# A change to a kernel

A Trainium2 kernel in raw Bass. Each change is traced through the code before it is run; then its result is given, and at the end why.

## The inputs

From the reference program:

~~~python
kernel_name = 'mk_cond_resid_d2_seqx_r2_8d4c5d'
~~~

The reference program's inputs, by name, type and shape:

~~~text
x: float32 [8, 1024, 512]
itok_BxS_0_999: int32 [8, 1024]
itok_BxS_0_4: int32 [8, 1024]
cond_512: float32 [8, 256]
cond_64: float32 [8, 64]
fside_Bx32_0: float32 [8, 32]
mask_BxS_ik0: int32 [8, 1024]
L0_cond_pw_g: float32 [500, 512]
L0_cond_pw_b: float32 [500, 512]
L0_cond_cp_g: float32 [5, 512]
L0_cond_cp_b: float32 [5, 512]
L0_cond_tm_g: float32 [5, 512]
L0_cond_tm_b: float32 [5, 512]
L0_cond_ms_g: float32 [3, 512]
L0_cond_ms_b: float32 [3, 512]
L0_cond_mem_W1: float32 [256, 512]
L0_cond_mem_b1: float32 [512]
L0_cond_mem_W2: float32 [512, 512]
L0_cond_mem_b2: float32 [512]
L0_cond_mem_g: float32 [512]
L0_cond_mem_be: float32 [512]
L0_cond_noi_W1: float32 [64, 512]
L0_cond_noi_b1: float32 [512]
L0_cond_noi_W2: float32 [512, 512]
L0_cond_noi_b2: float32 [512]
L0_cond_noi_g: float32 [512]
L0_cond_noi_be: float32 [512]
L0_cond_res_W1: float32 [32, 512]
L0_cond_res_b1: float32 [512]
L0_cond_res_W2: float32 [512, 512]
L0_cond_res_b2: float32 [512]
L0_cond_res_g: float32 [512]
L0_cond_res_be: float32 [512]
L0_cond_int_W1: float32 [3072, 512]
L0_cond_int_b1: float32 [512]
L0_cond_int_W2: float32 [512, 512]
L0_cond_int_b2: float32 [512]
L0_cond_int_g: float32 [512]
L0_cond_int_be: float32 [512]
L0_cond_aw: float32 [6]
L1_cond_weight: float32 [512, 512]
L1_cond_bias: float32 [512]
L1_cond_affine_w: float32 [512, 256]
L1_cond_affine_b: float32 [512]
~~~

## The kernel

This version passes the check below. Parts that the changes do not touch are left out, as marked.

~~~python
from contextlib import ExitStack
import concourse.bass as bass
from concourse import mybir
F32 = mybir.dt.float32
F32R = mybir.dt.float32r
I32 = mybir.dt.int32
U16 = mybir.dt.uint16
ALU = mybir.AluOpType
ACT = mybir.ActivationFunctionType
AX = mybir.AxisListType
P = 128
D = 512
C = D // P
BATCH, SEQ = 8, 1024
TOKENS = BATCH * SEQ
TILES = TOKENS // P
GROUP = 512
TPG = GROUP // P
GROUPS = TOKENS // GROUP
# ... lines 20 to 25 stand in the diff
GAIN = 1.0 / 16.0
MAGIC = 1597463007.0
COL_G, COL_BE, COL_B2, COL_BIAS, COL_AFFB, COL_B1 = range(6)
GBUF, GCBUF = 3, 1
def bank_uses():
    uses = [("rows", 0)] + [("gt", 0, c) for c in range(4)] + [("gs", 0, c) for c in range(3)]
    uses += [("h", 0, 0), ("gs", 0, 3), ("h", 0, 1), ("mlp_h",), ("h", 0, 2), ("h", 0, 3)]
    uses += [("mlp_c",), ("batch",), ("dsum",), ("rows", 1), ("dcoef",)] + [("gt", 1, c) for c in range(3)]
    for i in range(1, GROUPS):
        uses += [("gt", i, 3), ("gs", i, 0), ("gs", i, 1), ("var", i - 1), ("gs", i, 2), ("gs", i, 3)]
        if i + 1 < GROUPS:
            uses += [("rows", i + 1)] + [("gt", i + 1, c) for c in range(3)]
    return uses + [("var", GROUPS - 1), ("root", GROUPS - 1)]
def build(nc, x, x_turned, sel, idx_pw, idx_k, pw_table, cp_table, mlp_x, mem_w1, noi_res_w1, mlp_w2, mlp_rows, row_src,
          tab_src, int_w1, int_w2, cols_in, b2_row, aw, weight_t, affine_t, eye, sel_cmp, out):
    with ExitStack() as ctx:
        def sb(name, shape, dt=F32):
            return ctx.enter_context(nc.sbuf_tensor(name, shape, dt))
        def sem(name):
            return ctx.enter_context(nc.semaphore(name))
        wname = ("t", "s", "h", "x", "w2", "l1")
        rname = ("a", "b", "c")
        with ExitStack() as before:
            def early(name, shape):
                return before.enter_context(nc.sbuf_tensor(name, shape, F32))[:]
            early_hi = {n: early(f"early_hi_{n}", [P, C, D]) for n in wname}
            raw_w = {n: early(f"raw_{n}", [P, C, D]) for n in wname}
            tmp = {r: early(f"tmp_{r}", [P, C, GROUP]) for r in rname}
            sq12 = early("sq12", [P, 2, GROUP])
            whole = {r: early(f"whole_{r}", [P, C, GROUP]) for r in rname}
        w_hi = {n: sb(f"w_hi_{n}", [P, C, D], F32R) for n in wname}
        w_lo = {n: sb(f"w_lo_{n}", [P, C, D], F32R) for n in wname}
        lo = {r: sb(f"lo_{r}", [P, C, GROUP], F32R) for r in rname}
        sum_r = sb("sum_r", [P, 2, GROUP], F32R)
        hi = {r: sb(f"hi_{r}", [P, C, GROUP], F32R) for r in rname}
        xT = sb("xT", [P, 2, C, GROUP])
        xt = sb("xt", [P, 2, D])
        gb = sb("gb", [P, GBUF, 2, D])
        gc = sb("gc", [P, GCBUF, D])
        ug = sb("ug", [P, C, GROUP])
# ... lines 66 to 73 stand in the diff
        pw_ids = sb("pw_ids", [P, TILES], I32)
        k_ids = sb("k_ids", [P, TILES], I32)
        half = sb("half", [P, 1])
        cols = sb("cols", [P, 6, C])
        b2c = sb("b2c", [P, 2, C])
        style = sb("style", [P, C, BATCH])
        dcoef = sb("dcoef", [P, C, BATCH])
        biasc = sb("biasc", [P, C, BATCH])
        stat = sb("stat", [P, 4, 4])
        expand = sb("expand", [P, 4, 3, 4, 8])
        raw6 = sb("raw6", [P, 3, 6])
        mvx = sb("mvx", [P, 4, 2])
        vex = sb("vex", [P, 4, 1])
        mva = sb("mva", [P, 2, 2])
        vea = sb("vea", [P, 2, 1])
        ra = sb("ra", [P, 2, 1])
        soft = sb("soft", [P, 4, 6])
        wsm = soft[:, 3, :]
        ident, fold = eyes[:, 0:P], eyes[:, P:P + QUAD]
        ssum = sb("ssum", [P, C])
        bmv = sb("bmv", [P, 2])
        crow = sb("crow", [P, 4])
        w1_in, m_in = raw_w["x"], (early_hi["w2"], raw_w["w2"], early_hi["x"])
# ... lines 97 to 103 stand in the diff
        mrows = xT[0:TROWS, 1]
        mh = sq0[:]
        mhT = root[:, 0:C * TROWS].rearrange("p (c r) -> p c r", c=C)
        mx = root[:, C * TROWS:GROUP].rearrange("p (c r) -> p c r", c=C)
        sstyle = mx
        small = root[:, 0:2 * C * BATCH].rearrange("p (k c b) -> p k c b", k=2, c=C)
        row_split = sum_r[:].rearrange("p k t -> p (k t)")[:, 0:6 * C * QUAD].rearrange("p (n c r) -> p n c r", n=3, c=C)
# ... lines 111 to 113 left out
        sq = (sq0[:], sq12[:, 0, :], sq12[:, 1, :], sq12[:, 0, :])
        pre = ctx.enter_context(nc.psum_tensor("pre", [P, C, GROUP], F32))
        uy = ctx.enter_context(nc.psum_tensor("uy", [P, 2, GROUP], F32))
        turn = ctx.enter_context(nc.psum_tensor("turn", [P, 2, GROUP], F32))
        ld = {n: sem(f"ld_{n}") for n in (
            "ids", "aw", "mx", "cols", "cmp", "eyes", "x2", "x3", "tab_t", "tab_s", "row", "w1", "mrows", "m0", "m1", "m2",
            "b2", "w_r", "w_m", "w_n", "w_w2", "w_l1", "gc1", "gc2", "gb3")}
        w_loaded = {n: [sem(f"w_loaded_{n}_{k}") for k in range(parts)] for n, parts in (("t", 4), ("s", 2), ("h", 1))}
        xt_loaded = [sem(f"xt_loaded_{u}") for u in range(2)]
        xT_loaded = [[sem(f"xT_loaded_{u}_{c}") for c in range(C)] for u in range(2)]
        sel_loaded = sem("sel_loaded")
        gb_loaded = [sem(f"gb_loaded_{u}") for u in range(GBUF)]
# ... lines 126 to 132 stand in the diff
        mlp1_mm, mlp1_add, mlp_act, mlp_hT = sem("mlp1_mm"), sem("mlp1_add"), sem("mlp_act"), sem("mlp_hT")
        mlp2_mm, c_var, c_rs, c_ready, cT_ready = sem("mlp2_mm"), sem("c_var"), sem("c_rs"), sem("c_ready"), sem("cT_ready")
# ... lines 135 to 142 stand in the diff
        x_var, x_rstd = sem("x_var"), sem("x_rstd")
        e_ready, a1_done, a_done = sem("e_ready"), sem("a1_done"), sem("a_done")
        a_var, a_rstd = sem("a_var"), sem("a_rstd")
        q_done, gate_done, h_hi, h_lo = sem("q_done"), sem("gate_done"), sem("h_hi"), sem("h_lo")
# ... lines 147 to 154 stand in the diff
        x_hi, x_lo, xbe_done, pre_ready = sem("x_hi"), sem("x_lo"), sem("xbe_done"), sem("pre_ready")
        hid_raw, hid_hi, hid_lo = sem("hid_raw"), sem("hid_hi"), sem("hid_lo")
        u_ready, sq_done, y_ready = sem("u_ready"), sem("sq_done"), sem("y_ready")
        x1_raw, x1_hi, x1_lo, y_done = sem("x1_raw"), sem("x1_hi"), sem("x1_lo"), sem("y_done")
        last_rstd, last_scaled = sem("last_rstd"), sem("last_scaled")
        turn_filled, uy_read = sem("turn_filled"), sem("uy_read")
# ... lines 161 to 165 left out
        def filled(eng, *use):
            eng.wait_ge(turn_filled, use_of[use] + 1)
# ... lines 168 to 172 left out
        def y_place(i, o):
            return tmp["b"][:, o, :] if i == GROUPS - 2 else ug[:, o, :]
        def x1_ring(i):
            return "c" if i == GROUPS - 1 else "a"
        def last_read(use):
# ... lines 178 to 182 left out
            if k in ("var", "rows"):
                return (var_read if k == "var" else v_done), use[1] + 1
            return {"mlp_h": (style_ready, 1), "mlp_c": (cT_ready, 3), "batch": (bias_ready, 1),
                    "dsum": (dsum_copied, 1), "dcoef": (dco_in, 1)}[k]
# ... lines 187 to 211 left out
        def turned(t):
            i, j = t // TPG, t % TPG
            place = whole["b"][:, j + 1, :] if j < 2 or (j == 2 and i > 1) else tmp["c"][:, j, :]
# ... lines 215 to 222 left out
        def _(sp):
            def put(name, place, source):
                sp.dma_start(place, source).then_inc(ld[name], 16)
            def square(w):
                return w.rearrange("(c p) d -> p c d", p=P)
            def w1_part(k):
                return square(int_w1[k * D:(k + 1) * D, :])
# ... lines 230 to 237 left out
            def load_xT(i, c):
                if i > 1:
                    sp.wait_ge(out_stored[c], 16 * (i - 1))
                sp.dma_start(xT[:, i % 2, c, :], x_turned[c * P:(c + 1) * P, i * GROUP:(i + 1) * GROUP]).then_inc(
                    xT_loaded[i % 2][c], 16)
            def load_sel(i):
                after(sp, rows_ready, i)
                sp.dma_start(sel_in[:], sel[:, i * GROUP:(i + 1) * GROUP]).then_inc(sel_loaded, 16)
            def store(i, c):
                sp.wait_ge(y_done, i * C + c + 1)
                sp.dma_start(out[c * P:(c + 1) * P, i * GROUP:(i + 1) * GROUP], xT[:, i % 2, c, :]).then_inc(out_stored[c], 16)
# ... lines 249 to 257 left out
            load_xt(1)
            put("x2", x_stage[2], x[2 * P:3 * P, :])
            put("x3", x_stage[3], x[3 * P:4 * P, :])
            load_sel(0)
            load_xT(0, 0)
# ... lines 263 to 269 stand in the diff
            put("w1", w1_in[:, 0:2, :], square(mem_w1))
            put("w1", w1_in[:, 2, :], noi_res_w1)
            put("w1", aff_raw, square(affine_t))
            put("mrows", mrows, mlp_rows)
            put_part("h", 0, 0)
            put("row", row_raw, row_src)
            for m in range(3):
                put(f"m{m}", m_in[m], square(mlp_w2[m]))
            sp.wait_ge(mlp1_mm, 1)
            put("w_r", wr_in, w1_part(4))
            put("b2", b2_in, b2_row.rearrange("(a d) -> a d", a=1).to_broadcast([P, D]))
# ... lines 281 to 283 left out
            put("w_m", wm_in, w1_part(2))
            sp.wait_ge(mlp2_mm, 1)
            put("w_w2", raw_w["w2"], square(int_w2))
            sp.wait_ge(turn_filled, use_of["h", 0, 3] + 1)
            put("w_n", wn_in, w1_part(3))
# ... lines 289 to 293 left out
            put("w_l1", raw_w["l1"], square(weight_t))
# ... lines 295 to 326 left out
            for i in (GROUPS - 2, GROUPS - 1):
                for c in range(C):
                    store(i, c)
            for c in range(C):
                sp.wait_ge(out_stored[c], 16 * GROUPS)
        @block.gpsimd
# ... lines 333 to 338 stand in the diff
                    b = k + (k > 2)
                    if b < TPG:
                        pool.wait_ge(turn_filled, use_of["h", 0, b] + 1)
                    else:
                        turn_landed(pool, b)
# ... lines 344 to 350 left out
            def rstd_x(t):
                if t >= 4:
                    pool.wait_ge(a_done, t - 3)
                pool.wait_ge(x_var, t + 1)
                nc.gpsimd.tensor_tensor(stat[:, t % 4, 0:1], vex[:, t % 4, :], half[:], ALU.pow).then_inc(x_rstd, 1)
# ... lines 356 to 359 left out
            def low_h_weights(c):
                pool.wait_ge(hi_done["h"], c + 1)
                nc.gpsimd.tensor_tensor(w_lo["h"][:, c, :], raw_w["h"][:, c, :], w_hi["h"][:, c, :].bitcast(F32),
                                        ALU.subtract).then_inc(lo_done["h"], 1)
            for t in range(4):
                rstd_x(t)
# ... lines 366 to 381 left out
            nc.gpsimd.tensor_tensor(crow[0:TROWS, 3:4], crow[0:TROWS, 2:3], half[0:TROWS, :], ALU.pow).then_inc(c_rs, 1)
            pool.wait_ge(row_hi_done, 1)
            nc.gpsimd.tensor_tensor(row_lo, row_raw.rearrange("p (n c r) -> p n c r", n=3, c=C), row_hi.bitcast(F32),
                                    ALU.subtract).then_inc(row_lo_done, 1)
# ... lines 386 to 389 left out
            rstd_x(4)
            rstd_x(5)
# ... lines 392 to 395 left out
            rstd_x(6)
            rstd_x(7)
            rstd_a(6)
            for i in range(1, GROUPS):
                f = (i + 1) * TPG
                more = i + 1 < GROUPS
                gather_gb(f - 1)
# ... lines 403 to 412 stand in the diff
                    gather_gc(f + 1)
                    rstd_a(f + 1)
                    gather_gc(f + 2)
                    rstd_x(f + 2)
                    rstd_x(f + 3)
                    rstd_a(f + 2)
            pool.wait_ge(var_read, GROUPS)
            nc.gpsimd.tensor_tensor(last_root, last_var, half[:].to_broadcast([P, TPG]), ALU.pow).then_inc(last_rstd, 1)
        @block.scalar
        def _(act):
            def put(name, place, source):
                act.dma_start(place, source).then_inc(ld[name], 16)
            def high(n, c, scale):
                act.wait_ge(w_loaded[n][c * len(w_loaded[n]) // C], 16)
                nc.scalar.activation(w_hi[n][:, c, :], raw_w[n][:, c, :], ACT.Copy, scale=scale).then_inc(hi_done[n], 1)
            def table_high(n):
                act.wait_ge(ld[f"tab_{n}"], 16)
                nc.scalar.activation(tab[n][:], tab_raw[n], ACT.Copy).then_inc(tab_hi[n], 1)
            def gate(t):
                act.wait_ge(q_done, t + 1)
                act.wait_ge(a_rstd, t + 1)
                nc.scalar.activation(gb_tile(t)[:, 1, :], gb_tile(t)[:, 0, :], ACT.Copy, scale=ra[:, t % 2, :]).then_inc(gate_done, 1)
            def split_t(i, c):
                act.wait_ge(t_raw, i * C + c + 1)
                nc.scalar.activation(hi["a"][:, c, :], tmp["a"][:, c, :], ACT.Copy).then_inc(t_hi, 1)
            def split_s(i, c):
# ... lines 439 to 441 left out
                nc.scalar.activation(hi["b"][:, c, :], tmp["b"][:, c, :], ACT.Copy).then_inc(s_hi, 1)
            def part_halves(t):
                act.wait_ge(gate_done, t + 1)
                nc.scalar.activation(apart(t).rearrange("p (s d) -> p s d", s=2), gb_tile(t)[:, 1, :].bitcast(U16).rearrange("p (d s) -> p s d", s=2),
                                     ACT.Copy).then_inc(halves_apart, 1)
            def join_halves(t):
                turn_landed(act, t)
                act.wait_ge(u_ready, t // TPG * C)
                nc.scalar.activation(whole["c"][:, t % TPG, :].bitcast(U16).rearrange("p (d s) -> p s d", s=2),
                                     turned(t).rearrange("p (s d) -> p s d", s=2), ACT.Copy).then_inc(halves_joined, 1)
            def split_h(i, j):
# ... lines 453 to 457 left out
                nc.scalar.activation(lo["c"][:, j, :], src, ACT.Copy).then_inc(h_hi, 1)
            def split_x(i, c):
                xT_arrived(act, i, c)
                act.wait_ge(s_used, i * C + c + 1)
                nc.scalar.activation(hi["b"][:, c, :], xT[:, i % 2, c, :], ACT.Copy).then_inc(x_hi, 1)
# ... lines 463 to 469 stand in the diff
                nc.scalar.activation(tmp["c"][:, o, :], pre[:, o, :], ACT.Silu, bias=biasc[:, o, i // 2:i // 2 + 1]).then_inc(hid_raw, 1)
                act.wait_ge(hid_raw, i * C + o + 1)
                nc.scalar.activation(hi["c"][:, o, :], tmp["c"][:, o, :], ACT.Copy).then_inc(hid_hi, 1)
            def u_out(i, o):
                act.wait_ge(u_ready, i * C + o + 1)
                if o < 3:
                    after(act, root_ready, i)
                else:
                    act.wait_ge(sq_added, 3 * i + 1)
                nc.scalar.activation(sq[o], uy[:, u_use(i, o) % 2, :], ACT.Square, bias=b2c[:, 0, o:o + 1]).then_inc(sq_done, 1)
                after(act, y_done, min(i - 1, GROUPS - 3) * C + o + 1)
# ... lines 481 to 488 stand in the diff
            def add_be(i, c):
                act.wait_ge(x_lo, i * C + c + 1)
                nc.scalar.activation(xT[:, i % 2, c, :], xT[:, i % 2, c, :], ACT.Identity, bias=cols[:, COL_BE, c:c + 1]).then_inc(xbe_done, 1)
            def split_x1(i, c):
# ... lines 493 to 497 left out
                nc.scalar.activation(hi[x1_ring(i)][:, c, :], xT[:, i % 2, c, :], ACT.Copy, scale=style[:, c, i // 2:i // 2 + 1]).then_inc(x1_hi, 1)
            def y_out(i, o):
# ... lines 500 to 502 left out
                    act.wait_ge(pre_ready, GROUPS * C)
                bank = pre[:, o, :] if i == GROUPS - 1 else uy[:, o % 2, :]
                nc.scalar.activation(y_place(i, o), bank, ACT.Identity, bias=cols[:, COL_BIAS, o:o + 1],
                                     scale=dcoef[:, o, i // 2:i // 2 + 1]).then_inc(uy_read, 1)
# ... lines 507 to 519 stand in the diff
            split_rows(0)
            act.wait_ge(aw_ready, 2)
            high("t", 0, wsm[:, 1:2])
            high("t", 1, wsm[:, 1:2])
# ... lines 524 to 529 stand in the diff
            split_t(0, 3)
            high("s", 0, wsm[:, 5:6])
            split_s(0, 0)
            high("s", 1, wsm[:, 5:6])
            split_s(0, 1)
# ... lines 535 to 537 left out
            nc.scalar.activation(mh[TROWS:P, :], uy[TROWS:P, 0, :], ACT.Copy).then_inc(mlp_act, 1)
# ... lines 539 to 542 left out
            nc.scalar.activation(mh[0:TROWS, :], mh[0:TROWS, :], ACT.Silu).then_inc(mlp_act, 1)
# ... lines 544 to 548 left out
            nc.scalar.activation(raw_w["h"], raw_w["h"], ACT.Copy, scale=wsm[:, 0:1]).then_inc(h_scaled, 1)
# ... lines 550 to 555 left out
            nc.scalar.activation(row_hi, row_raw.rearrange("p (n c r) -> p n c r", n=3, c=C), ACT.Copy).then_inc(row_hi_done, 1)
# ... lines 557 to 563 left out
            nc.scalar.activation(wsum, wr_in, ACT.Copy, scale=wsm[:, 4:5]).then_inc(wr_scaled, 1)
            act.wait_ge(wx_sum, 1)
            nc.scalar.activation(w_hi["x"][:], wsum, ACT.Copy).then_inc(hi_done["x"], 1)
            act.wait_ge(batch_mm, 1)
            nc.scalar.activation(mh[0:TROWS, :], uy[0:TROWS, 0, :], ACT.Copy).then_inc(batch_copied, 1)
# ... lines 569 to 573 left out
            nc.scalar.activation(brow_lo, uy[QUAD:2 * QUAD, 1, :], ACT.Copy).then_inc(low_copied, 1)
# ... lines 575 to 578 left out
            nc.scalar.activation(squares, raw_w["l1"], ACT.Square).then_inc(l1_sq, 1)
# ... lines 580 to 582 left out
            nc.scalar.activation(mh, filled(act, "dsum"), ACT.Copy).then_inc(dsum_copied, 1)
            for c in range(2):
                nc.scalar.activation(w_hi["l1"][:, c, :], raw_w["l1"][:, c, :], ACT.Copy).then_inc(hi_done["l1"], 1)
            hidden(0, 3)
            for c in range(2, C):
                nc.scalar.activation(w_hi["l1"][:, c, :], raw_w["l1"][:, c, :], ACT.Copy).then_inc(hi_done["l1"], 1)
# ... lines 589 to 592 left out
            filled(act, "dcoef")
# ... lines 594 to 601 left out
            for i in range(1, GROUPS):
                n, more = i + 1, i + 1 < GROUPS
# ... lines 604 to 661 left out
                if more:
# ... lines 663 to 678 left out
        def _(dve):
            steps = [0]
            def link(ins):
                steps[0] += 1
                ins.then_inc(step, 1)
                dve.wait_ge(step, steps[0])
            def low(n, c, scale):
                dve.wait_ge(hi_done[n], c + 1)
                nc.vector.scalar_tensor_tensor(out=w_lo[n][:, c, :], in0=raw_w[n][:, c, :], scalar=scale, in1=w_hi[n][:, c, :].bitcast(F32),
                                               op0=ALU.mult, op1=ALU.subtract).then_inc(lo_done[n], 1)
            def low_table(n):
                dve.wait_ge(tab_hi[n], 1)
                q = slice(QUAD, 2 * QUAD)
                nc.vector.tensor_tensor(tab[n][q, :], tab_raw[n][q, :], tab[n][q, :].bitcast(F32), ALU.subtract).then_inc(tab_ready[n], 1)
            def x_moment(t):
                xt_arrived(dve, t)
                link(nc.vector.bn_stats(raw6[:, 0, :], xt_tile(t)))
                link(nc.vector.bn_aggr(mvx[:, t % 4, :], raw6[:, 0, :]))
                nc.vector.tensor_scalar(vex[:, t % 4, :], mvx[:, t % 4, 1:2], EPS, None, ALU.add).then_inc(x_var, 1)
            def expand_stat(t):
                dve.wait_ge(x_rstd, t + 1)
                link(nc.vector.scalar_tensor_tensor(out=stat[:, t % 4, 1:2], in0=mvx[:, t % 4, 0:1], scalar=-1.0, in1=stat[:, t % 4, 0:1],
                                                    op0=ALU.mult, op1=ALU.mult))
                if t >= TPG:
                    dve.wait_ge(turn_filled, use_of["rows", t // TPG - 1] + 1)
                src = stat[:, t % 4, :].unsqueeze(1).unsqueeze(3).to_broadcast([P, 3, 4, 8])
                nc.vector.tensor_copy(expand[:, t % 4], src).then_inc(e_ready, 1)
            def first_norm(t):
# ... lines 707 to 709 left out
                nc.vector.scalar_tensor_tensor(out=g, in0=xt_tile(t), scalar=mvx[:, t % 4, 0:1], in1=g,
                                               op0=ALU.subtract, op1=ALU.mult).then_inc(a1_done, 1)
                dve.wait_ge(a1_done, t + 1)
                nc.vector.scalar_tensor_tensor(out=g, in0=g, scalar=stat[:, t % 4, 0:1], in1=b,
                                               op0=ALU.mult, op1=ALU.add).then_inc(a_done, 1)
                dve.wait_ge(a_done, t + 1)
                link(nc.vector.bn_stats(raw6[:, 1, :], g))
                link(nc.vector.bn_aggr(mva[:, t % 2, :], raw6[:, 1, :]))
                after(dve, a_rstd, t - 1)
                nc.vector.tensor_scalar(vea[:, t % 2, :], mva[:, t % 2, 1:2], EPS, None, ALU.add).then_inc(a_var, 1)
            def second_norm(t):
                gc_arrived(dve, t)
                g = gb_tile(t)[:, 0, :]
                nc.vector.scalar_tensor_tensor(out=g, in0=g, scalar=mva[:, t % 2, 0:1], in1=gc_tile(t),
                                               op0=ALU.subtract, op1=ALU.mult).then_inc(q_done, 1)
            def pick_rows(i):
                bank = filled(dve, "rows", i)
                dve.wait_ge(sel_loaded, 16 * (i + 1))
                nc.vector.scalar_tensor_tensor(out=sel_in[:].bitcast(F32), in0=sel_in[:], scalar=cmp[:, 0:1], in1=bank[0:TROWS, :],
                                               op0=ALU.is_equal, op1=ALU.mult).then_inc(v_done, 1)
            def low_rows(i):
                dve.wait_ge(rows_hi, i + 1)
                q = slice(2 * QUAD, TROWS)
                nc.vector.tensor_tensor(rows[q, :], sel_in[q, :].bitcast(F32), rows[q, :].bitcast(F32), ALU.subtract).then_inc(rows_ready, 1)
            def make_t(i, c):
                bank = filled(dve, "gt", i, c)
                xT_arrived(dve, i, c)
                if i == 0:
                    dve.wait_ge(vmat_ready, 1)
# ... lines 739 to 742 left out
                nc.vector.tensor_tensor(tmp["a"][:, c, :], bank, xT[:, i % 2, c, :], ALU.mult).then_inc(t_raw, 1)
            def low_t(i, c):
                dve.wait_ge(t_hi, i * C + c + 1)
                nc.vector.tensor_tensor(lo["a"][:, c, :], tmp["a"][:, c, :], hi["a"][:, c, :].bitcast(F32), ALU.subtract).then_inc(t_lo, 1)
            def make_s(i, c):
# ... lines 748 to 750 left out
                nc.vector.tensor_tensor(tmp["b"][:, c, :], bank, xT[:, i % 2, c, :], ALU.mult).then_inc(s_raw, 1)
            def low_s(i, c):
                dve.wait_ge(s_hi, i * C + c + 1)
                nc.vector.tensor_tensor(lo["b"][:, c, :], tmp["b"][:, c, :], hi["b"][:, c, :].bitcast(F32), ALU.subtract).then_inc(s_lo, 1)
            def low_h(i, j):
                src = filled(dve, "h", i, j) if i == 0 else whole["c"][:, j, :]
                dve.wait_ge(h_hi, i * TPG + j + 1)
                nc.vector.tensor_tensor(hi["c"][:, j, :], src, lo["c"][:, j, :].bitcast(F32), ALU.subtract).then_inc(h_lo, 1)
            def low_x(i, c):
                dve.wait_ge(x_hi, i * C + c + 1)
                nc.vector.tensor_tensor(lo["b"][:, c, :], xT[:, i % 2, c, :], hi["b"][:, c, :].bitcast(F32), ALU.subtract).then_inc(x_lo, 1)
            def low_hid(i, o):
                dve.wait_ge(hid_hi, i * C + o + 1)
                nc.vector.tensor_tensor(lo["c"][:, o, :], tmp["c"][:, o, :], hi["c"][:, o, :].bitcast(F32), ALU.subtract).then_inc(hid_lo, 1)
            def add_square(i, k):
                dve.wait_ge(sq_done, i * C + k + 1)
                after(dve, sq_added, 3 * i + k - 1)
                if k < 3:
                    nc.vector.tensor_tensor(sq0[:], sq0[:], sq[k], ALU.add).then_inc(sq_added, 1)
# ... lines 770 to 795 stand in the diff
                    dve.wait_ge(root_ready, i + 1)
                    rstd = root[:]
                else:
                    rstd = filled(dve, "root", i)
                link(nc.vector.tensor_tensor(ug[:, c, :], ug[:, c, :], rstd, ALU.mult))
                dve.wait_ge(xbe_done, i * C + c + 1)
                nc.vector.tensor_tensor(xT[:, i % 2, c, :], ug[:, c, :], xT[:, i % 2, c, :], ALU.add).then_inc(x1_raw, 1)
            def low_x1(i, c):
                dve.wait_ge(x1_hi, i * C + c + 1)
                nc.vector.scalar_tensor_tensor(out=lo[x1_ring(i)][:, c, :], in0=xT[:, i % 2, c, :], scalar=style[:, c, i // 2:i // 2 + 1],
                                               in1=hi[x1_ring(i)][:, c, :].bitcast(F32), op0=ALU.mult, op1=ALU.subtract).then_inc(x1_lo, 1)
# ... lines 807 to 815 left out
            def finish(i, o):
                dve.wait_ge(uy_read, y_use(i, o) + 1)
                place = y_place(i, o)
                link(nc.vector.tensor_scalar(place, place, CLAMP, -CLAMP, ALU.min, ALU.max))
                nc.vector.tensor_tensor(xT[:, i % 2, o, :], place, xT[:, i % 2, o, :], ALU.add).then_inc(y_done, 1)
            nc.vector.memset(tmp["a"][:, 0, 0:2], 1.0 / D).then_inc(vmat_set, 1)
            link(nc.vector.memset(stat[:, :, 2:3], 1.0))
            link(nc.vector.memset(stat[:, :, 3:4], 0.0))
            x_moment(0)
            x_moment(1)
            expand_stat(0)
            x_moment(2)
            expand_stat(1)
            dve.wait_ge(ld["aw"], 16)
            link(nc.vector.tensor_reduce(soft[:, 2, 1:2], soft[:, 0, :], AX.X, ALU.max))
            nc.vector.tensor_scalar(soft[:, 2, 0:1], soft[:, 2, 1:2], -1.0, None, ALU.mult).then_inc(aw_max, 1)
            x_moment(3)
            expand_stat(2)
            dve.wait_ge(aw_exp, 1)
            link(nc.vector.tensor_reduce(soft[:, 2, 2:3], soft[:, 1, :], AX.X, ALU.add))
# ... lines 836 to 838 left out
            nc.vector.tensor_scalar(wsm, soft[:, 1, :], soft[:, 2, 3:4], None, ALU.mult).then_inc(aw_ready, 1)
# ... lines 840 to 869 left out
            nc.vector.tensor_tensor(mh[0:TROWS, :], uy[0:TROWS, 0, :], mrows[:, 0, :], ALU.add).then_inc(mlp1_add, 1)
# ... lines 871 to 880 left out
            nc.vector.tensor_copy(mhT, bank[:, :, 0:TROWS]).then_inc(mlp_hT, 1)
            dve.wait_ge(ld["cols"], 16)
            nc.vector.scalar_tensor_tensor(out=style[:], in0=bank[:, :, TROWS:TROWS + BATCH], scalar=GAIN,
                                           in1=cols[:, COL_AFFB, :].unsqueeze(2).to_broadcast([P, C, BATCH]),
                                           op0=ALU.mult, op1=ALU.add).then_inc(style_ready, 1)
# ... lines 886 to 890 left out
            dve.wait_ge(style_ready, 1)
            style4 = style[:].unsqueeze(2).to_broadcast([P, C, 4, BATCH])
            nc.vector.tensor_tensor(sstyle.rearrange("p c (r b) -> p c r b", b=BATCH), style4, style4, ALU.mult).then_inc(style_ready, 1)
            dve.wait_ge(mlp2_mm, 1)
            link(nc.vector.tensor_tensor(mh[0:TROWS, :], uy[0:TROWS, 0, :], mrows[:, 1, :], ALU.add))
            link(nc.vector.bn_stats(raw6[0:TROWS, 2, :], mh[0:TROWS, :]))
            link(nc.vector.bn_aggr(crow[0:TROWS, 0:2], raw6[0:TROWS, 2, :]))
            nc.vector.tensor_scalar(crow[0:TROWS, 2:3], crow[0:TROWS, 1:2], EPS, None, ALU.add).then_inc(c_var, 1)
# ... lines 899 to 901 left out
            link(nc.vector.tensor_scalar(mh[0:TROWS, :], mh[0:TROWS, :], crow[0:TROWS, 0:1], crow[0:TROWS, 3:4], ALU.subtract, ALU.mult))
            link(nc.vector.tensor_tensor(mh[0:TROWS, :], mh[0:TROWS, :], mrows[:, 2, :], ALU.mult))
            nc.vector.tensor_tensor(mh[0:TROWS, :], mh[0:TROWS, :], mrows[:, 3, :], ALU.add).then_inc(c_ready, 1)
            dve.wait_ge(wr_scaled, 1)
            dve.wait_ge(ld["w_m"], 16)
            link(nc.vector.scalar_tensor_tensor(out=wsum.rearrange(flat), in0=wm_in.rearrange(flat), scalar=wsm[:, 2:3],
                                                in1=wsum.rearrange(flat), op0=ALU.mult, op1=ALU.add))
            bank = filled(dve, "mlp_c")
            for m in range(3):
                quad = slice(QUAD * m, QUAD * (m + 1))
                src = bank[:, 0:C * TROWS].rearrange("p (c r) -> p c r", c=C)[:, :, quad]
                nc.vector.tensor_scalar(mhT[:, :, quad], src, wsm[:, 2 + m:3 + m], None, ALU.mult).then_inc(cT_ready, 1)
            x_moment(4)
            dve.wait_ge(ld["w_n"], 16)
            nc.vector.scalar_tensor_tensor(out=wsum.rearrange(flat), in0=wn_in.rearrange(flat), scalar=wsm[:, 3:4],
                                           in1=wsum.rearrange(flat), op0=ALU.mult, op1=ALU.add).then_inc(wx_sum, 1)
            dve.wait_ge(ld["w_w2"], 16)
            link(nc.vector.tensor_reduce(ssum[:], raw_w["w2"], AX.X, ALU.add))
            nc.vector.tensor_scalar(ssum[:], ssum[:], -1.0 / D, None, ALU.mult).then_inc(w2_mean, 1)
            x_moment(5)
# ... lines 922 to 925 left out
            nc.vector.tensor_tensor(w_lo["x"][:].rearrange(flat), wsum.rearrange(flat), w_hi["x"][:].bitcast(F32).rearrange(flat),
                                    ALU.subtract).then_inc(lo_done["x"], 1)
# ... lines 928 to 931 left out
            link(nc.vector.tensor_tensor(brow, uy[0:QUAD, 1, :], brow_lo, ALU.add))
            link(nc.vector.tensor_copy(tab["b"][0:QUAD, :], brow))
            link(nc.vector.tensor_copy(tab["b"][2 * QUAD:TROWS, :], brow))
            nc.vector.tensor_tensor(tab["b"][QUAD:2 * QUAD, :], brow, tab["b"][0:QUAD, :].bitcast(F32), ALU.subtract).then_inc(tab_ready["b"], 1)
            bank = filled(dve, "batch")
            nc.vector.tensor_tensor(biasc[:], bank[:, 0:C * QUAD].rearrange("p (c r) -> p c r", c=C)[:, :, 0:BATCH],
                                    cols[:, COL_B1, :].unsqueeze(2).to_broadcast([P, C, BATCH]), ALU.add).then_inc(bias_ready, 1)
            first_norm(5)
            second_norm(5)
            x_moment(6)
            x_moment(7)
            expand_stat(6)
            for c in range(C):
                dve.wait_ge(hi_done["w2"], c + 1)
                nc.vector.scalar_tensor_tensor(out=w_lo["w2"][:, c, :], in0=raw_w["w2"][:, c, :], scalar=ssum[:, c:c + 1],
                                               in1=w_hi["w2"][:, c, :].bitcast(F32), op0=ALU.add, op1=ALU.subtract).then_inc(lo_done["w2"], 1)
            expand_stat(7)
            dve.wait_ge(ld["b2"], 16)
            link(nc.vector.bn_stats(raw6[:, 2, :], b2_in))
            link(nc.vector.bn_aggr(bmv[:], raw6[:, 2, :]))
            link(nc.vector.tensor_scalar(b2c[:, 0, :], cols[:, COL_B2, :], bmv[:, 0:1], None, ALU.subtract))
            nc.vector.tensor_tensor(b2c[:, 1, :], b2c[:, 0, :], cols[:, COL_G, :], ALU.mult).then_inc(b2_ready, 1)
# ... lines 954 to 959 left out
            bank = filled(dve, "dcoef")
            nc.vector.tensor_scalar(small[:, 1], bank[:, 0:C * QUAD].rearrange("p (c r) -> p c r", c=C)[:, :, 0:BATCH], DEMOD_EPS, None,
                                    ALU.add).then_inc(dco_in, 1)
# ... lines 963 to 973 left out
            make_t(1, 2)
            low("l1", 3, 1.0)
            for i in range(1, GROUPS):
                n, more = i + 1, i + 1 < GROUPS
# ... lines 978 to 983 stand in the diff
                low_t(i, 3)
                low_s(i, 0)
                make_s(i, 1)
                first_norm(f - 1)
# ... lines 988 to 992 left out
                make_s(i, 3)
                if i > 1:
                    low_h(i, 2)
                low_s(i, 2)
# ... lines 997 to 1007 stand in the diff
                if i > 1:
                    low_h(i, 3)
                all_x1(i - 1)
# ... lines 1011 to 1016 stand in the diff
                    first_norm(f)
                    finish(i - 1, 0)
                    second_norm(f)
                    first_norm(f + 1)
                    finish(i - 1, 1)
                    second_norm(f + 1)
                    x_moment(f + 2)
                    finish(i - 1, 2)
                    x_moment(f + 3)
# ... lines 1026 to 1032 left out
                if more:
                    pick_rows(n)
                low_hid(i, 3)
                if more:
# ... lines 1037 to 1041 left out
                if more:
# ... lines 1043 to 1045 left out
                if more:
# ... lines 1047 to 1050 left out
            nc.vector.tensor_copy(last_var, bank[:, 0:TPG]).then_inc(var_read, 1)
            finish(i - 1, 0)
            dve.wait_ge(last_rstd, 1)
            nc.vector.scalar_tensor_tensor(out=last_diag, in0=ident.unsqueeze(1).to_broadcast([P, TPG, P]), scalar=float(D),
                                           in1=last_root.unsqueeze(2).to_broadcast([P, TPG, P]), op0=ALU.mult,
                                           op1=ALU.mult).then_inc(last_scaled, 1)
# ... lines 1057 to 1062 left out
        def _(pe):
# ... lines 1064 to 1071 left out
            def transposes(bank, src, rows_in, width):
                for c in range(C):
                    last = pe.transpose(bank[:, c * width:c * width + rows_in], src[:, c * P:(c + 1) * P], ident[0:rows_in, 0:rows_in])
                last.then_inc(turn_filled, 1)
            def rows_in(i):
                bank = fill("rows", i)
                for j in range(TPG):
                    pe.wait_ge(e_ready, i * TPG + j + 1)
                    src = expand[:, j].rearrange("p q s k -> p (q s k)")
                    last = pe.transpose(bank[0:TROWS, j * P:(j + 1) * P], src, ident)
                last.then_inc(turn_filled, 1)
            def gain(which, i, c):
                bank = fill("g" + which, i, c)
# ... lines 1085 to 1090 stand in the diff
                t = i * TPG + j
                pe.wait_ge(gate_done, t + 1)
                transposes(bank, gb_tile(t)[:, 1, :], P, P)
# ... lines 1094 to 1101 stand in the diff
                pe.wait_ge(hi_sem, hi_n)
                for o in range(C):
                    if first:
                        after(pe, hid_raw, (i - 1) * C + o + 1)
                    pe.matmul(pre[:, o, :], w_hi[n][:, c, o * P:(o + 1) * P], high, start=first, stop=False)
# ... lines 1107 to 1118 left out
            def unit_h(i, c):
                by_chunk("h", i, c, h_high[:, :, c, :], h_rest[:, :, c, :], h_hi, (i + 1) * TPG, h_lo, (i + 1) * TPG, h_used)
            def offsets(i):
                for o in range(C):
                    last = pe.matmul(pre[:, o, :], tab["b"][:, o * P:(o + 1) * P], rows[:], start=False, stop=False)
# ... lines 1124 to 1129 stand in the diff
                        last.then_inc(pre_ready, 1)
                last.then_inc(b_used, 1)
            def unit_x(i, o):
                if i == 0 and o == 0:
                    pe.wait_ge(lo_done["x"], 1)
# ... lines 1135 to 1172 left out
            def last_variance():
                bank = fill("var", GROUPS - 1)
                pe.wait_ge(sq_added, 3 * GROUPS)
                for j in range(TPG):
                    last = pe.matmul(bank[:, j:j + 1], sq0[:, j * P:(j + 1) * P], vmat[:, 0:1].bitcast(F32), start=True, stop=True)
                last.then_inc(turn_filled, 1)
            def spread_root():
                bank = fill("root", GROUPS - 1)
                pe.wait_ge(last_scaled, 1)
                pe.matmul(bank, vmat[:, 0:1].bitcast(F32).to_broadcast([P, P]), last_diag.rearrange("p j t -> p (j t)"),
                          start=True, stop=True).then_inc(turn_filled, 1)
# ... lines 1184 to 1197 left out
            def mlp_first():
# ... lines 1199 to 1204 left out
                pe.matmul(uy[TROWS:P, 0, :], mx[:, 1, :], aff_raw[:, 1, :], start=False, stop=True).then_inc(mlp1_mm, 1)
# ... lines 1206 to 1233 left out
            def batch_cols():
                bank = fill("batch")
                pe.wait_ge(batch_copied, 1)
                for o in range(C):
                    last = pe.matmul(bank[:, o * QUAD:(o + 1) * QUAD], mh[0:TROWS, o * P:(o + 1) * P], fold[0:TROWS, :], start=True, stop=True)
                last.then_inc(turn_filled, 1)
            def demod_rows():
                bank = fill("dsum")
                pe.wait_ge(l1_sq, 1)
                pe.wait_ge(style_ready, 2)
                for c in range(C):
                    last = pe.matmul(bank[QUAD * c:QUAD * (c + 1), :], sstyle[:, c, :], squares[:, c, :], start=True, stop=True)
                last.then_inc(turn_filled, 1)
            def demod_cols():
# ... lines 1248 to 1251 left out
                last.then_inc(turn_filled, 1)
# ... lines 1253 to 1299 left out
            for i in range(1, GROUPS):
                n, more = i + 1, i + 1 < GROUPS
# ... lines 1302 to 1337 left out
def kernel(**inputs):
# ... lines 1339 to 1357 left out
    tab_src = np.zeros((2, TROWS, D), f32)
# ... lines 1359 to 1401 left out
~~~

## The check

Each version is built for the chip and then run in the instruction-level simulator with its race detector on. The run must end, and the outputs must be finite and agree with the reference within bounds. A version can fail by a data race, a semaphore race, a deadlock, NaN or inf, wrong values, a read of memory that it has not written, or a refusal by the build. The simulator fills memory that was never written with NaN and refuses most reads of bytes that still belong to an earlier tile. The race detector takes semaphore waits and drains, with what follows from them, as order. Queue order serves between TensorE's matmuls and transposes, except in the row-tile case below; on another engine it does not order a compute instruction's write after an earlier compute instruction's read, whatever the distance. It also counts as data races, when nothing orders them, two engines on one PSUM bank and 32-partition quadrant, reads included; two matmuls from different row tiles of one tiling mode into one bank and quadrant; and two Pool instructions in which different Q7 cores both read or both write the same 16 partitions, the cores being counted from each operand's start partition. A wait on an engine's compute instruction covers its earlier compute instructions. Most reads of SBUF or PSUM bytes last written under another tensor's name are refused, padding included.

## Change 1, to the kernel above

~~~diff
--- before.py
+++ after.py
@@ -20,6 +20,7 @@
 KINDS, SCALES = 5, 3
 QUAD = 32
 TROWS = 3 * QUAD
+HALF = P // 2
 EPS = 1e-5
 DEMOD_EPS = 1e-8
 CLAMP = 256.0
@@ -66,8 +67,8 @@
         sq0 = sb("sq0", [P, GROUP])
         root = sb("root", [P, GROUP])
         sel_in = sb("sel_in", [TROWS, GROUP], I32)
-        rows = sb("rows", [TROWS, GROUP], F32R)
-        tab = {n: sb(f"tab_{n}", [TROWS, D], F32R) for n in "tsb"}
+        rows = sb("rows", [P, GROUP], F32R)
+        tab = {n: sb(f"tab_{n}", [P, D], F32R) for n in "tsb"}
         eyes = sb("eyes", [P, P + QUAD])
         vmat = sb("vmat", [P, 2], F32R)
         cmp = sb("cmp", [TROWS, 1])
@@ -97,7 +98,7 @@
         wm_in, wn_in, wr_in, wsum = early_hi["l1"], raw_w["l1"], raw_w["x"], early_hi["w2"]
         x_stage = {2: ug[:, 0, :], 3: ug[:, 1, :]}
         b2_in, row_raw = ug[:, 2, :], ug[:, 3, 0:3 * C * QUAD]
-        tab_raw = {"t": tmp["b"][0:TROWS, 0, :], "s": tmp["b"][0:TROWS, 1, :]}
+        tab_raw = {"t": tmp["b"][:, 0, :], "s": tmp["b"][:, 1, :]}
         aff_raw, gc_stage = early_hi["l1"][:, 0:2, :], {1: early_hi["l1"][:, 2, :], 2: early_hi["l1"][:, 3, :]}
         gb_stage = raw_w["l1"][:, 0:2, :]
         squares = early_hi["l1"]
@@ -126,7 +127,8 @@
         gc_loaded = [sem(f"gc_loaded_{u}") for u in range(GCBUF)]
         out_stored = [sem(f"out_stored_{c}") for c in range(C)]
         aw_max, aw_exp, aw_ready = sem("aw_max"), sem("aw_exp"), sem("aw_ready")
-        half_set, stat_set, vmat_set, vmat_ready = sem("half_set"), sem("stat_set"), sem("vmat_set"), sem("vmat_ready")
+        half_set, vmat_set, vmat_ready = sem("half_set"), sem("vmat_set"), sem("vmat_ready")
+        quad_zero, quad_set = sem("quad_zero"), sem("quad_set")
         tab_hi, tab_ready = {n: sem(f"tab_hi_{n}") for n in "ts"}, {n: sem(f"tab_ready_{n}") for n in "tsb"}
         row_hi_done, row_lo_done = sem("row_hi_done"), sem("row_lo_done")
         hi_done, lo_done = {n: sem(f"hi_done_{n}") for n in wname}, {n: sem(f"lo_done_{n}") for n in wname}
@@ -135,8 +137,7 @@
         table_mm, batch_mm = sem("table_mm"), sem("batch_mm")
         batch_copied, bias_ready, low_copied, dsum_copied = (
             sem(n) for n in ("batch_copied", "bias_ready", "low_copied", "dsum_copied"))
-        style_ready, l1_sq, dco_in, dco_ready = (
-            sem(n) for n in ("style_ready", "l1_sq", "dco_in", "dco_ready"))
+        style_ready, l1_sq, dco_in = (sem(n) for n in ("style_ready", "l1_sq", "dco_in"))
         wr_scaled, wx_sum, w2_mean, b2_ready = (
             sem(n) for n in ("wr_scaled", "wx_sum", "w2_mean", "b2_ready"))
         step, h_scaled = sem("step"), sem("h_scaled")
@@ -147,8 +148,8 @@
         halves_apart, halves_joined = sem("halves_apart"), sem("halves_joined")
         halves_turned = [sem(f"halves_turned_{j}") for j in range(TPG)]
         v_done, rows_hi, rows_ready, b_used = sem("v_done"), sem("rows_hi"), sem("rows_ready"), sem("b_used")
-        sq_added, sum_hi, sum_lo, var_read, root_step, root_ready = (
-            sem(n) for n in ("sq_added", "sum_hi", "sum_lo", "var_read", "root_step", "root_ready"))
+        sq_added, sq_folded, sum_hi, sum_lo, var_read, root_ready = (
+            sem(n) for n in ("sq_added", "sq_folded", "sum_hi", "sum_lo", "var_read", "root_ready"))
         t_raw, t_hi, t_lo, t_used = sem("t_raw"), sem("t_hi"), sem("t_lo"), sem("t_used")
         s_raw, s_hi, s_lo, s_used = sem("s_raw"), sem("s_hi"), sem("s_lo"), sem("s_used")
         h_used = sem("h_used")
@@ -263,7 +264,7 @@
             for c in range(1, C):
                 put_part("t", 1, c)
                 load_xT(0, c)
-            put("tab_s", tab_raw["s"], tab_src[1])
+            put("tab_s", tab_raw["s"][0:TROWS, :], tab_src[1])
             put_part("s", 5, 0)
             put_part("s", 5, 1)
             put("mx", mx, mlp_x)
@@ -333,6 +334,8 @@
         def _(pool):
             nc.gpsimd.memset(half[:], -0.5).then_inc(half_set, 1)
             pool.wait_ge(half_set, 1)
+            nc.gpsimd.memset(tmp["b"][TROWS:P, 0:2, :], 0.0).then_inc(quad_zero, 1)
+            pool.wait_ge(quad_zero, 1)
             def gather_gb(t):
                 if t > 3:
                     k = gb_slot(t) - GBUF
@@ -403,10 +406,10 @@
                 gather_gc(f - 1)
                 rstd_a(f - 1)
                 if more:
-                    rstd_x(f)
                     gather_gb(f)
                     gather_gb(f + 1)
                     gather_gc(f)
+                    rstd_x(f)
                     gather_gb(f + 2)
                     rstd_x(f + 1)
                     rstd_a(f)
@@ -463,7 +466,7 @@
             def split_rows(i):
                 act.wait_ge(v_done, i + 1)
                 after(act, b_used, i)
-                nc.scalar.activation(rows[:], sel_in[:].bitcast(F32), ACT.Copy).then_inc(rows_hi, 1)
+                nc.scalar.activation(rows[0:TROWS, :], sel_in[:].bitcast(F32), ACT.Copy).then_inc(rows_hi, 1)
             def hidden(i, o):
                 act.wait_ge(pre_ready, i * C + o + 1)
                 act.wait_ge(h_used, (i + 1) * C)
@@ -481,8 +484,8 @@
                 nc.scalar.activation(ug[:, o, :], uy[:, o % 2, :], ACT.Identity, bias=b2c[:, 1, o:o + 1],
                                      scale=cols[:, COL_G, o:o + 1]).then_inc(uy_read, 1)
             def split_sum(i):
-                act.wait_ge(sq_added, 3 * i + 3)
-                nc.scalar.activation(sum_r[:, 0, :], sq0[:], ACT.Copy).then_inc(sum_hi, 1)
+                act.wait_ge(sq_folded, i + 1)
+                nc.scalar.activation(sum_r[0:HALF, 0, :], sq0[0:HALF, :], ACT.Copy).then_inc(sum_hi, 1)
             def read_var(i):
                 bank = filled(act, "var", i)
                 nc.scalar.activation(sq[2], bank, ACT.Copy).then_inc(var_read, 1)
@@ -507,13 +510,15 @@
             put("eyes", eyes[:], eye)
             put("cmp", cmp[:], sel_cmp)
             put("aw", soft[:, 0, :], aw.rearrange("(a k) -> a k", a=1).to_broadcast([P, 6]))
-            put("tab_t", tab_raw["t"], tab_src[0])
+            put("tab_t", tab_raw["t"][0:TROWS, :], tab_src[0])
             act.dma_start(raw_w["t"][:, 0, :], int_w1[D:D + P, :]).then_inc(w_loaded["t"][0], 16)
             put("ids", pw_ids[:], idx_pw)
             put("ids", k_ids[:], idx_k)
             put("cols", cols[:], cols_in)
             act.wait_ge(vmat_set, 1)
             nc.scalar.activation(vmat[:], tmp["a"][:, 0, 0:2], ACT.Copy).then_inc(vmat_ready, 1)
+            act.wait_ge(quad_zero, 1)
+            nc.scalar.activation(rows[TROWS:P, :], tab_raw["t"][TROWS:P, :], ACT.Copy).then_inc(quad_set, 1)
             act.wait_ge(aw_max, 1)
             nc.scalar.activation(soft[:, 1, :], soft[:, 0, :], ACT.Exp, bias=soft[:, 2, 0:1]).then_inc(aw_exp, 1)
             table_high("t")
@@ -524,6 +529,7 @@
             split_t(0, 0)
             split_t(0, 1)
             table_high("s")
+            nc.scalar.activation(tab["b"][TROWS:P, :], tab_raw["s"][TROWS:P, :], ACT.Copy).then_inc(quad_set, 1)
             high("t", 2, wsm[:, 1:2])
             split_t(0, 2)
             high("t", 3, wsm[:, 1:2])
@@ -770,26 +776,24 @@
                 else:
                     nc.vector.scalar_tensor_tensor(out=sq0[:], in0=sq[k], scalar=C * EPS, in1=sq0[:],
                                                    op0=ALU.add, op1=ALU.add).then_inc(sq_added, 1)
+            def fold_sum(i):
+                dve.wait_ge(sq_added, 3 * i + 3)
+                nc.vector.tensor_tensor(sq0[0:HALF, :], sq0[0:HALF, :], sq0[HALF:P, :], ALU.add).then_inc(sq_folded, 1)
             def low_sum(i):
                 dve.wait_ge(sum_hi, i + 1)
-                nc.vector.tensor_tensor(sum_r[:, 1, :], sq0[:], sum_r[:, 0, :].bitcast(F32), ALU.subtract).then_inc(sum_lo, 1)
-            def inverse_root(v, y, h, chain, done):
-                chain(nc.vector.tensor_scalar(y.bitcast(I32), v.bitcast(I32), -0.5, MAGIC, ALU.mult, ALU.add))
-                chain(nc.vector.tensor_tensor(h, y, y, ALU.mult))
-                chain(nc.vector.tensor_tensor(h, v, h, ALU.mult))
-                chain(nc.vector.scalar_tensor_tensor(out=h, in0=h, scalar=-10.0 / 3.0, in1=h, op0=ALU.add, op1=ALU.mult))
-                chain(nc.vector.scalar_tensor_tensor(out=y, in0=h, scalar=5.0, in1=y, op0=ALU.add, op1=ALU.mult))
-                chain(nc.vector.tensor_tensor(h, y, y, ALU.mult))
-                chain(nc.vector.scalar_tensor_tensor(out=h, in0=h, scalar=-27.0 / 1024.0, in1=v, op0=ALU.mult, op1=ALU.mult))
-                nc.vector.scalar_tensor_tensor(out=y, in0=h, scalar=9.0 / 16.0, in1=y, op0=ALU.add, op1=ALU.mult).then_inc(done, 1)
-            root_steps = [0]
+                nc.vector.tensor_tensor(sum_r[HALF:P, 0, :], sq0[0:HALF, :], sum_r[0:HALF, 0, :].bitcast(F32), ALU.subtract).then_inc(sum_lo, 1)
+            def inverse_root(v, y, h):
+                link(nc.vector.tensor_scalar(y.bitcast(I32), v.bitcast(I32), -0.5, MAGIC, ALU.mult, ALU.add))
+                link(nc.vector.tensor_tensor(h, y, y, ALU.mult))
+                link(nc.vector.tensor_tensor(h, v, h, ALU.mult))
+                link(nc.vector.scalar_tensor_tensor(out=h, in0=h, scalar=-10.0 / 3.0, in1=h, op0=ALU.add, op1=ALU.mult))
+                link(nc.vector.scalar_tensor_tensor(out=y, in0=h, scalar=5.0, in1=y, op0=ALU.add, op1=ALU.mult))
+                link(nc.vector.tensor_tensor(h, y, y, ALU.mult))
+                link(nc.vector.scalar_tensor_tensor(out=h, in0=h, scalar=-27.0 / 1024.0, in1=v, op0=ALU.mult, op1=ALU.mult))
+                return nc.vector.scalar_tensor_tensor(out=y, in0=h, scalar=9.0 / 16.0, in1=y, op0=ALU.add, op1=ALU.mult)
             def find_root(i):
-                def chain(ins):
-                    root_steps[0] += 1
-                    ins.then_inc(root_step, 1)
-                    dve.wait_ge(root_step, root_steps[0])
                 dve.wait_ge(var_read, i + 1)
-                inverse_root(sq[2], root[:], sq0[:], chain, root_ready)
+                inverse_root(sq[2], root[:], sq0[:]).then_inc(root_ready, 1)
             def make_x1(i, c):
                 dve.wait_ge(uy_read, u_use(i, c) + 1)
                 if i + 1 < GROUPS:
@@ -978,6 +982,7 @@
                 f = n * TPG
                 low_t(i, 2)
                 add_square(i - 1, 3)
+                fold_sum(i - 1)
                 make_t(i, 3)
                 make_s(i, 0)
                 low_sum(i - 1)
@@ -997,11 +1002,8 @@
                 low_s(i, 3)
                 if i == 1:
                     dve.wait_ge(dco_in, 1)
-                    inverse_root(small[:, 1], dcoef[:], small[:, 0], link, dco_ready)
-                    dve.wait_ge(dco_ready, 1)
+                    link(inverse_root(small[:, 1], dcoef[:], small[:, 0]))
                     low_h(i, 2)
-                if more:
-                    x_moment(f)
                 if i == 1:
                     low_h(i, 3)
                 find_root(i - 1)
@@ -1011,6 +1013,7 @@
                 for c in range(C):
                     low_x(i, c)
                 if more:
+                    x_moment(f)
                     x_moment(f + 1)
                     expand_stat(f)
                     expand_stat(f + 1)
@@ -1085,6 +1088,7 @@
                 pe.wait_ge(rows_ready, i + 1)
                 if i == 0:
                     pe.wait_ge(tab_ready[which], 1)
+                    pe.wait_ge(quad_set, 1)
                 pe.matmul(bank, tab[which][:, c * P:(c + 1) * P], rows[:], start=True, stop=True).then_inc(turn_filled, 1)
             def turn_h(i, j):
                 bank = fill("h", i, j)
@@ -1094,8 +1098,7 @@
             def variance(i):
                 bank = fill("var", i)
                 pe.wait_ge(sum_lo, i + 1)
-                pe.matmul(bank, vmat[:, 0:1].to_broadcast([P, P]), sum_r[:, 0, :], start=True, stop=False)
-                pe.matmul(bank, vmat[:, 0:1].to_broadcast([P, P]), sum_r[:, 1, :], start=False, stop=True).then_inc(turn_filled, 1)
+                pe.matmul(bank, vmat[:, 0:1].to_broadcast([P, P]), sum_r[:, 0, :], start=True, stop=True).then_inc(turn_filled, 1)
             def by_chunk(n, i, c, high, rest, hi_sem, hi_n, lo_sem, lo_n, used, first=False):
                 if i == 0:
                     pe.wait_ge(hi_done[n], c + 1)
@@ -1124,6 +1127,7 @@
                 last.then_inc(b_used, 1)
             def first_offsets():
                 pe.wait_ge(tab_ready["b"], 1)
+                pe.wait_ge(quad_set, 2)
                 for o in range(C):
                     last = pe.matmul(pre[:, o, :], tab["b"][:, o * P:(o + 1) * P], rows[:], start=False, stop=o < 2)
                     if o < 2:
~~~

### Trace

1. Hunks, in the diff's order.
- `HALF = P // 2` is 64.
- `rows` and the three `tab` tensors grow from 96 to 128 partitions; free bytes are unchanged.
- `tab_raw` views all 128 partitions of `tmp["b"][:, 0, :]` and `[:, 1, :]`.
- Semaphores: `stat_set`, `dco_ready`, `root_step` go; `quad_zero`, `quad_set`, `sq_folded` come.
- The `tab_s` and `tab_t` loads are limited to 0:96.
- Pool zeroes `tmp["b"][96:128, 0:2, :]`; `rstd_x(f)` moves behind three gathers.
- ACT: `split_rows` writes `rows[0:96]`; `split_sum` handles 64 partitions; two zero copies are added, into `rows` and `tab["b"]`.
- DVE: new `fold_sum`; `low_sum` writes `sum_r[64:128, 0, :]`; `inverse_root` uses `link`; `x_moment(f)` moves later.
- PE: `quad_set` waits; one variance matmul in place of two.

2. Question: are partitions 96:128 written before the 128-row matmuls read them? `rows[TROWS:P, :]` comes from `tab_raw["t"][TROWS:P, :]` after `act.wait_ge(quad_zero, 1)`, and increments `quad_set` to 1. `table_high("t")` and `table_high("s")` copy all 128 partitions on ACT, after that same wait and their load waits. `tab["b"][TROWS:P, :]` brings `quad_set` to 2. `gain` waits for 1 and `first_offsets` for 2, with `tab_ready` for the rest. The `quad_zero` wait also covers the read of both chunks, since one memset makes them. The zeros are finite and the products add nothing. Closed by these waits.

3. Question: can `make_s(0, 1)` overwrite `tmp["b"][96:128, 1, :]` before the new copy into `tab["b"]` has read it? The copy precedes `high("t", 2, ...)` and `split_t(0, 2)` on ACT. The chunk-0 `make_s` and `low_s` of group 0 are in omitted lines. `make_s(0, 0)` touches only chunk 0, read by the first copy, and its `gs` matmul follows `quad_set` 1. If the omitted prologue has `low_s(0, 0)` or `low_t(0, 2)` ahead of `make_s(0, 1)`, their `s_hi` or `t_hi` wait covers the copy. Nothing printed shows a fault, and the deciding order is left out.

4. Pool order: can the move of `rstd_x(f)` close a cycle? For i=1, f=8: Pool now issues `gather_gb(8)`, `gather_gb(9)`, `gather_gc(8)` and only then waits for `x_var >= 9`. DVE gives that in `x_moment(8)`, after `all_x1(0)` and four `low_x(1, c)`. The gathers need buffers freed by earlier tiles; the printed part of `gather_gb` waits on turns of earlier tiles, while the body of the gathers is left out. DVE's `first_norm(8)` comes after `expand_stat(8)`, which waits for `x_rstd`. No edge from the three gathers to `x_moment(8)` is printed. For i=15, `more` is false and neither moved call occurs.

5. Removed semaphores: `chain` linked `root_step`; `link` now does the same on `step`, with its count in `steps`. `find_root` gives `root_ready` on the returned last instruction, so consumers still see i+1. In the dcoef case `link(inverse_root(...))` both increments and waits. No printed line still uses the removed names.

6. Overlays: the early tensors line up with the later ones, so `sum_r` shares bytes with `sq12`. Could `sum_r[:, 0, :]` be written while `sq[3]`, that is `sq12[:, 0, :]`, is being read? The reader is `add_square(i, 3)`, and its increment takes `sq_added` to 3i+3 (3 for i=0, 48 for i=15). `fold_sum` waits for that and `split_sum` waits for `sq_folded`, so it follows. The next write of `sq[1]` in `u_out` is behind `root_ready`, which is behind `var_read`, which is behind the variance matmul. That is ordered.

7. Variance value: hi on 0:64 and lo on 64:128, summed by one 128-row matmul with weights 1/D, gives the folded total. `low_sum` reads `sq0[0:HALF, :]` and `sum_r[0:HALF, 0, :]`, both from partition 0, and writes from 64. Its inputs agree; an output quadrant different from the last output's only makes an instruction held under the model on the VectorE page. The sixteenth group uses `last_variance` on the unfolded `sq0` with all 128 rows, and the printed `fold_sum` call is only for i-1, so 0 to 14.

8. Operands of the remaining new DVE instruction:
`nc.vector.tensor_tensor(sq0[0:HALF, :], sq0[0:HALF, :], sq0[HALF:P, :], ALU.add)`.
`sq0` is `sb("sq0", [P, GROUP])`, thus SBUF. in0 starts at partition 0, quadrant 0; in1 starts at partition 64, quadrant 2. Is that legal for two SBUF tensor inputs? The Trainium skill's VectorE page, on two Vector instructions with no wait between them, says that the compiler back end compares the start partitions of the SBUF inputs of `tensor_tensor`, and refuses the instruction with NCC_IBIR297 when they differ. 0 and 64 differ. The same page also names this instruction the first party of a possible hang.

9. Does anything exempt it? The page's stated exemption is for a pointer scalar in PSUM with other opcodes; here both are SBUF tensors. The other cross-quadrant work printed avoids the case: `brow` takes one input from `uy`, which is PSUM, and `low_table` uses one slice `q` for both inputs. `fold_sum(i - 1)` is called unconditionally at the top of every loop trip from i=1, so the instruction is in the program fifteen times.

10. Remaining places: the Pool memset starts at 96 with 32 partitions and touches SBUF only. ACT copies at 96:128 keep start partitions equal. The single matmul has K=128 and 512 columns, which fits one bank. Nothing there is refused.

11. Weighing: the refusal of `fold_sum` is certain on every schedule and is met at the build, before any simulation. The order of step 3 is only a possibility in unseen lines. The forecast is that the build refuses the kernel because the two SBUF inputs of `fold_sum` start at partitions 0 and 64.

Verdict before the run: the build refuses it (chance of passing: 5 in 100).

### Result

The version passed the check.

## Why change 1 passed

A near version failed with a data race:

~~~text
RaceCondition: Serialization hazard (Pool instruction with Q7 core 6 writing SBUF partitions 96-111 then Pool instruction with Q7 core 0 writing SBUF partitions 96-111): the earlier instruction is Pool instruction #5 and engine Pool is only synchronized with Pool instructions through #4 when the current instruction issues; two Q7 cores both reading, or both writing, the same 16 SBUF partitions at the same time can corrupt data and hang the Pool engine (seen on trn2 hardware). Make the Pool engine wait for the earlier instruction's completion before it issues the current one.
Earlier instruction:
[cut]
~~~

From that version to this one:

~~~diff
--- before.py
+++ after.py
@@ -334,6 +334,7 @@
         def _(pool):
             nc.gpsimd.memset(half[:], -0.5).then_inc(half_set, 1)
+            pool.wait_ge(half_set, 1)
             nc.gpsimd.memset(tmp["b"][TROWS:P, 0:2, :], 0.0).then_inc(quad_zero, 1)
-            pool.wait_ge(half_set, 1)
+            pool.wait_ge(quad_zero, 1)
             def gather_gb(t):
                 if t > 3:
@@ -406,8 +407,8 @@
                 rstd_a(f - 1)
                 if more:
-                    rstd_x(f)
                     gather_gb(f)
                     gather_gb(f + 1)
                     gather_gc(f)
+                    rstd_x(f)
                     gather_gb(f + 2)
                     rstd_x(f + 1)
@@ -515,8 +516,8 @@
             put("ids", k_ids[:], idx_k)
             put("cols", cols[:], cols_in)
+            act.wait_ge(vmat_set, 1)
+            nc.scalar.activation(vmat[:], tmp["a"][:, 0, 0:2], ACT.Copy).then_inc(vmat_ready, 1)
             act.wait_ge(quad_zero, 1)
             nc.scalar.activation(rows[TROWS:P, :], tab_raw["t"][TROWS:P, :], ACT.Copy).then_inc(quad_set, 1)
-            act.wait_ge(vmat_set, 1)
-            nc.scalar.activation(vmat[:], tmp["a"][:, 0, 0:2], ACT.Copy).then_inc(vmat_ready, 1)
             act.wait_ge(aw_max, 1)
             nc.scalar.activation(soft[:, 1, :], soft[:, 0, :], ACT.Exp, bias=soft[:, 2, 0:1]).then_inc(aw_exp, 1)
@@ -1004,6 +1005,4 @@
                     link(inverse_root(small[:, 1], dcoef[:], small[:, 0]))
                     low_h(i, 2)
-                if more:
-                    x_moment(f)
                 if i == 1:
                     low_h(i, 3)
@@ -1015,4 +1014,5 @@
                     low_x(i, c)
                 if more:
+                    x_moment(f)
                     x_moment(f + 1)
                     expand_stat(f)
~~~

The risky place is the new Pool memset of `tmp["b"][TROWS:P, 0:2, :]`. Its operand starts at 96, so core 0 writes partitions 96-111. `half[:]` starts at 0, so there core 6 writes them. Two cores would write the same 16 partitions in consecutive Pool instructions. The first `pool.wait_ge(half_set, 1)`, between the two memsets, keeps this right.

The near version had that wait after the second memset. Its message names core 6, then core 0, on 96-111, with Pool synchronized only through #4 and #5 still open. The zeroing memset is the only new Pool instruction and the only printed one that starts at 96, and in the Pool block only the `half` memset precedes it, so these two are the pair.

The rule is in the check's text and the message, with cores counted from the operand's start. The GPSIMD page adds that Pool order is no barrier between cores.

`pool.wait_ge(quad_zero, 1)` guards the other side: `rstd_x` writes `stat` from partition 0, core 6 again on 96-111. The near version lacked this wait too, but its message names the other pair; the removal of this wait alone was not run.

`fold_sum` mixes quadrants 0 and 2, yet nothing refused it. By the VectorE page's hang model (on a chip, not run), `make_t` and `make_s` follow with one SBUF input each and no second read. `low_sum` waits for `sum_hi`, which ACT raises only after `sq_folded`.

The trace in hindsight. Steps 8 and 9 report the page and the code correctly; the false step is step 11, with the verdict, which made of them a certain refusal at the build. It was assumed that the check's build applies the compiler back end's NCC_IBIR297. The VectorE page gives that refusal for `tensor_tensor`; this build accepted `sq0[0:HALF, :]` with `sq0[HALF:P, :]`. The hang that step 8 mentioned was never followed through `make_t`, `make_s` and `low_sum`, where the page's own clause finds no partner; the passing version does contain the `fold_sum` instruction.

Step 10 passed over the real risk with "touches SBUF only". The check's sentence on Q7 cores counted from each operand's start partition, set beside starts 0 and 96, showed the conflict, and the two `wait_ge` lines showed its closure. Step 11 called the refusal "certain on every schedule", which was too strong.

To carry over. When a Pool instruction is added whose operand starts at another partition than its neighbours', map the Q7 cores from each start and look for a completion wait before it and after it. A refusal stated for the compiler back end is not certain to be a refusal by the check's build.
